# A change to a kernel

A Trainium2 kernel in raw Bass. Each change is traced through the code before it is run; then its result is given, and at the end why.

## The inputs

From the reference program:

~~~python
kernel_name = 'mk_vit_tower_postln_d2_tok_img256_r4_d77a67'
~~~

The reference program's inputs, by name, type and shape:

~~~text
x: float32 [8, 1, 1024, 64]
L0_tok_d_gamma_batched: float32 [1024, 1024]
L0_tok_Wq: float32 [64, 64]
L0_tok_bq: float32 [64]
L0_tok_Wk: float32 [64, 64]
L0_tok_bk: float32 [64]
L0_tok_Wv: float32 [64, 64]
L0_tok_bv: float32 [64]
L0_tok_Wo: float32 [64, 64]
L0_tok_bo: float32 [64]
L0_tok_prelu_a: float32 []
L0_attn_in_proj_w: float32 [256, 64]
L0_attn_conv_w: float32 [128, 1, 4]
L0_attn_conv_b: float32 [128]
L0_attn_sel_w: float32 [48, 128]
L0_attn_dt_w: float32 [128, 16]
L0_attn_dt_b: float32 [128]
L0_attn_A: float32 [128, 16]
L0_attn_D_param: float32 [128]
L0_attn_out_w: float32 [64, 128]
L0_ffn_gate_w: float32 [64, 16]
L0_ffn_gate_b: float32 [16]
L0_ffn_w1: float32 [16, 64, 128]
L0_ffn_w2: float32 [16, 64, 128]
L0_ffn_w3: float32 [16, 128, 64]
L1_attn_w_qkv: float32 [192, 64]
L1_attn_w_proj: float32 [64, 64]
L1_attn_b_proj: float32 [64]
L1_attn_rel_bias: float32 [127]
L1_ffn_route_id: int32 [64]
L1_ffn_Wi: float32 [128, 64]
L1_ffn_bi: float32 [128]
L1_ffn_Wr: float32 [2, 16, 128, 128]
L1_ffn_br: float32 [2, 16, 128]
L1_ffn_Ws: float32 [2, 1, 128, 128]
L1_ffn_bs: float32 [2, 1, 128]
L1_ffn_Wo: float32 [64, 128]
L1_ffn_bo: float32 [64]
~~~

## The kernel

This version passes the check below. Parts that the changes do not touch are left out, as marked.

~~~python
from contextlib import ExitStack
import numpy as np
import concourse.bass as bass
from concourse import mybir
F32 = mybir.dt.float32
BF16 = mybir.dt.bfloat16
I32 = mybir.dt.int32
ALU = mybir.AluOpType
ACT = mybir.ActivationFunctionType
AX = mybir.AxisListType
P = 128
B, T, D = 8, 1024, 64
PAIRS = B // 2
NT = T // P
CH = 512
NC = T // CH
NCH = 256
NN = T // NCH
E = 128
NS = 16
NX = 16
HID = 128
WS, H, HD = 64, 8, 8
NW = T // WS
LAYERS = 2
K_SPLIT = 3
EPS = 1e-5
SUM_STEPS = 6
WCOL = HID + 1
PER = dict(
    x_loaded=16, w_routed=16 * LAYERS * 2 * NT, stored=16,
    q_ps=NC, k_ps=NC, vw_ps=2, qk_sb=2 * NC, vw_sb=2, scores=2 * NT, masked=2 * NT, retained=2 * NT * NC,
    y_pos=2 * NC, y_neg=2 * NC, h0_ready=2 * NC, taps_ready=4,
    xin_ps=2, z_ps=2, z_ready=2, xc_ready=2, sel_ps=2, dt_ps=2, sel_hi=2, sel_split=2,
    dt_read=2, dt_ln=2, dt_ready=1, dt_late=1, u_ready=1, u_late=1,
    b_ps=2 * NS, c_ps=2 * NS, dA_ready=2 * NS, c_sb=2 * NS, dbu_ready=2 * NS, scanned=2 * NS, hc_ready=2 * NS + 1,
    y_summed=2 * NS + 1, y_copied=1, y_read=1 + NC, gated_y=1 + NC,
    logit_ps=1, x_high=NN, x_rest=NN, x_low=1, x_split=1, x_split_low=1, x_split_g1=1, top_diff=1, top_exp=1, hh_ps=4 * NX, silu_ready=4 * NX, hidden=4 * NX, expert_ps=4 * NX,
    gated=4 * NX, summed=4 * (NX - 1),
    q_zero=2, aq_ps=NC, ak_ps=NC, av_ps=2, k_copied=NC, q_blocks=2 * NC, k_blocks=NC * K_SPLIT, k_blocks_dve=NC * (H - K_SPLIT), v_blocks=4, att_ps=NW, biased=NW, row_max=NW,
    shifted=NW, att_exp=NW, probT_ps=NW, probT_sb=NW, pv_ps=NW, normed=NW, outT_ps=NW // 2, outT_sb=NW // 2,
    proj_ps=NW // 2,
    f_in_ps=2, f0_first=1, f0_second=1, l0_ps=2, l1_ps=2, l0_first=1, l0_second=1, l1_first=1, l1_second=1,
    r_ready=3 * NC, squared=4 * NN, var_ps=4 * NN, rstd=4 * NN, h_ready=4 * NN,
)
def build_tower(nc, i, out):
    with ExitStack() as ctx:
        def sb(name, shape, dt=F32):
            return ctx.enter_context(nc.sbuf_tensor(name, shape, dt))
        sem = {n: ctx.enter_context(nc.semaphore(n)) for n in PER}
        loaded = ctx.enter_context(nc.semaphore("loaded"))
        zeroed = ctx.enter_context(nc.semaphore("zeroed"))
        fold_ps = ctx.enter_context(nc.semaphore("fold_ps"))
        fold_sb = ctx.enter_context(nc.semaphore("fold_sb"))
        mix_loaded = ctx.enter_context(nc.semaphore("mix_loaded"))
        decay_loaded = [ctx.enter_context(nc.semaphore(f"decay_loaded{s}")) for s in range(NT)]
        table_loaded = ctx.enter_context(nc.semaphore("table_loaded"))
        w12_loaded = ctx.enter_context(nc.semaphore("w12_loaded"))
        w12_split = ctx.enter_context(nc.semaphore("w12_split"))
        padded = ctx.enter_context(nc.semaphore("padded"))
        conv_folded = ctx.enter_context(nc.semaphore("conv_folded"))
        out_centred = ctx.enter_context(nc.semaphore("out_centred"))
        shared_ready = ctx.enter_context(nc.semaphore("shared_ready"))
        table_ready = ctx.enter_context(nc.semaphore("table_ready"))
        dve_chain = ctx.enter_context(nc.semaphore("dve_chain"))
        act_chain = ctx.enter_context(nc.semaphore("act_chain"))
        pair_done = ctx.enter_context(nc.semaphore("pair_done"))
# ... lines 68 to 94 left out
        table_dram = nc.dram_tensor("routed_table", (P, LAYERS, NX, WCOL), F32, kind="Internal").ap()
# ... lines 96 to 103 left out
        VEC = {n: k for k, n in enumerate(i["vec_names"])}
        def v(name, k=0):
            return vec[:, VEC[name] + k:VEC[name] + k + 1]
        vo_row = sb("vo_row", [P, P])
        gate_row = rows[:, 0:NX]
        rel_row = rows[:, NX:NX + WS]
        bc = sb("bc", [P, 2, T], BF16)
        xT = bc[:, :, :].bitcast(F32).rearrange("p a b -> p (a b)")
        even, odd = sb("h_even", [P, T]), sb("h_odd", [P, T])
        h = [even, odd, even, odd, even]
        work = sb("work", [P, 4 * T + 32])
        y_sum = work[:, 0:T]
        k_sb = work[:, 0:T]
        sq, rs = [work[:, k * T:(k + 1) * T] for k in (1, 2)]
        y_tok = work[:, 3 * T:4 * T].rearrange("p (t g d) -> p t g d", t=NT, g=2)
        taps = sb("taps", [P, 2, T + 3])
        xc = sb("xc", [P, 2, T])
        zs = sb("zs", [P, 2, T])
        steps = sb("steps", [P, LAYERS * 2 * NT * WCOL])
        dt = steps[:, 0:2 * T].rearrange("p (g t) -> p g t", g=2)
        u = steps[:, 2 * T:4 * T].rearrange("p (g t) -> p g t", g=2)
        scratch = sb("scratch", [P, 12, T])
        qk = dt
        vw = xc[:, 0, :].rearrange("p (a b) -> p a b", a=NT)
        y_pos, y_neg = zs[:, 0, :], zs[:, 1, :]
        w_ring = steps[:, :].rearrange("p (l g t c) -> p l g t c", l=LAYERS, g=2, t=NT)
        table = work[:, 0:LAYERS * NX * WCOL].rearrange("p (l e c) -> p l e c", l=LAYERS, e=NX)
        wsT = scratch[:, 6, 0:LAYERS * HID].rearrange("p (l c) -> p l c", l=LAYERS)
        in_src = scratch[:, 10, 0:E]
        out_sum = scratch[:, 7, 0:(NX + 4) * D // 2].rearrange("p (a b) -> p a b", a=NX + 4)
        w12 = [u, scratch[:, 8:10]]
        x_a = xc[:, 0, :].bitcast(BF16).rearrange("p (g t) -> p g t", g=2)
        x_b = xc[:, 1, :].bitcast(BF16).rearrange("p (g t) -> p g t", g=2)
        x_part = zs[:, 0, :].bitcast(BF16).rearrange("p (k t) -> p k t", k=2)
        x_left = zs[:, 1, :]
        logits, logits2, hit, pick1, pick2, gates = [
            scratch[:, 8 + k // 4, (k % 4) * 256:(k % 4 + 1) * 256].rearrange("p (g e) -> p g e", e=NX)
            for k in range(6)]
        m1 = sb("m1", [P, NT * 2])
        m2 = sb("m2", [P, NT * 2])
        mo = sb("mo", [P, NT * 2])
        g1 = sb("g1", [P, NT * 2])
        g2 = sb("g2", [P, NT * 2])
        acc = y_tok
        vb = sb("vb", [P, NW, H // 2, 2, 2, HD + 1])
        qb = scratch[:, 8:10].rearrange("p a (w q) -> p (a w) q", q=P)
        rmax = sb("rmax", [P, 2, H])
        rsum = sb("rsum", [P, 2, H])
        ps = ctx.enter_context(nc.psum_tensor("ps", [P, 8, CH], F32))
        def banks(k, n=2):
            return ps[:, k:k + n, :].rearrange("p a b -> p (a b)")
        block = ctx.enter_context(nc.Block())
        def att_bias(w):
            return sq[:, (w % 2) * CH:(w % 2 + 1) * CH]
        def att_shift(w):
            return rs[:, (w % 2) * CH:(w % 2 + 1) * CH]
        def att_prob(w):
            return xc[:, 0, (w % 2) * CH:(w % 2 + 1) * CH]
        def att_probT(w):
            return zs[:, 0, (w % 2) * CH:(w % 2 + 1) * CH]
        def att_out(m):
            return xc[:, 1, (m % 2) * P:(m % 2 + 1) * P]
        def att_outT(m):
            return zs[:, 1, (m % 2) * P:(m % 2 + 1) * P]
        kb = scratch[:, 0:8].rearrange("p a (w h k) -> p (a w) h k", w=2, h=H)
        def dA_slot(k):
            return scratch[:, k % 2]
        def dbu_slot(k):
            return scratch[:, 2 + k % 2]
        def c_slot(k):
            return scratch[:, 4 + k % 2]
        def hs_slot(k):
            return scratch[:, 6 + k % 3]
        def hc_slot(k):
            return scratch[:, 9 + k % 3]
        def dt_pos(g):
            return rs if g else scratch[:, 4]
        def dt_neg(g):
            return sq if g else scratch[:, 2]
        def gated_out(k):
            return scratch[:, 6 + k % 2, 0:4 * D].rearrange("p (a b) -> p a b", a=4)
        def ffn_in(l, g):
            return scratch[:, 2 * l + g]
        SEL_BANK, DT_BANK = (0, 6), (2, 4)
        RES_BANK = (0, 0, 6, 4)
        VAR_BANKS = ((2, 3, 4, 5), (2, 3, 4, 5), (0, 1, 2, 3), (6, 7, 2, 3))
        def norm_chunk(bank, c):
            return banks(bank)[:, c * NCH:(c + 1) * NCH]
        def res_bias(k):
            return (None, None, out_bias[:, 0:1], out_bias[:, 1:2])[k]
        R_COUNT = (0, NC, 2 * NC, 2 * NC)
        def at(pair, name, n):
            return pair * PER[name] + n
        def link(e, chain, per_pair, pair, count, ins):
            count[0] += 1
            ins.then_inc(chain, 1)
            e.wait_ge(chain, pair * per_pair + count[0])
        @block.sync
        def _(sp):
            sp.wait_ge(zeroed, 1)
            for dst, src in [(wq_bd[0:D, 0:D], i["wq"]), (wq_bd[D:P, D:P], i["wq"]),
                             (wk_bd[0:D, 0:D], i["wk"]), (wk_bd[D:P, D:P], i["wk"]),
                             (vec[:, :], i["vec"]), (rows[:, :], i["rows"]),
                             (wvT[:, :], i["wvT"]), (wo_tok[:, :], i["wo_tok"]),
                             (sel_dt[:, :], i["sel_dt"]), (dt_wT[:, :], i["dt_wT"]), (consts[:, :], i["consts"])]:
                sp.dma_start(dst, src).then_inc(mix_loaded, 16)
            sp.dma_start(xT[:, :], i["x_first"]).then_inc(sem["x_loaded"], 16)
            sp.wait_ge(zeroed, 2)
            for s in range(NT):
                sp.dma_start(decayT[:, s, :], i["decayT"][:, s, :]).then_inc(decay_loaded[s], 16)
            for dst, src in [
                (in_src[0:D, :], i["in_xT"]), (in_src[D:P, :], i["in_xT"]), (in_x[:, :, :, :], i["taps"]), (in_z[0:D, 0, :], i["in_zT"]), (in_z[D:P, 1, :], i["in_zT"]), (selT[:, :], i["selT"]),
                (pick[:, :], i["pick"]), (out_wT, i["out_wT"]), (w3, i["w3"]),
                (foT, i["foT"]), (fiT[0:D, 0, :], i["fiT"]), (fiT[D:P, 1, :], i["fiT"]),
                (gate_bd[0:D, 0:NX], i["gate_w"]), (gate_bd[D:P, NX:2 * NX], i["gate_w"]),
                (aq_bd[0:D, 0:D], i["aqT"]), (aq_bd[D:P, D:P], i["aqT"]),
                (ak_bd[0:D, 0:D], i["akT"]), (ak_bd[D:P, D:P], i["akT"]),
                (av_bd[0:D, 0:D], i["avT"]), (av_bd[D:P, D:P], i["avT"]),
                (projT[0:D, 0, :], i["projT"]), (projT[D:P, 1, :], i["projT"]), (route[:, :], i["route"]),
            ]:
                sp.dma_start(dst, src).then_inc(loaded, 16)
            sp.wait_ge(table_ready, LAYERS)
            sp.dma_start(table_dram, table).then_inc(sem["stored"], 16)
            def move(pair, more):
                sp.wait_ge(sem["h_ready"], at(pair, "h_ready", NN))
                sp.wait_ge(sem["stored"], 16)
                if more:
                    sp.dma_start(xT[:, :], i["x_next"][:, bass.ts(pair, T)]).then_inc(sem["x_loaded"], 16)
                for g in range(2):
                    for j in range(NT):
                        expert = sp.value_load(route[:, bass.ds(pair * (2 * NT) + (g * NT + j), 1)],
                                               min_val=0, max_val=NX - 1)
                        for l in range(LAYERS):
                            sp.dma_start(w_ring[:, l, g, j, :], table_dram[:, l, bass.ds(expert, 1), :])\
                              .then_inc(sem["w_routed"], 16)
                sp.wait_ge(sem["h_ready"], at(pair, "h_ready", 4 * NN))
                sp.dma_start(out[:, bass.ts(pair, T)], h[4][:, :]).then_inc(sem["stored"], 16)
            with sp.Fori(0, PAIRS - 1) as pair:
                move(pair, True)
            move(PAIRS - 1, False)
            sp.wait_ge(sem["stored"], 16 * (PAIRS + 1))
        @block.gpsimd
        def _(pool):
# ... lines 247 to 260 left out
            for l in range(LAYERS):
                pool.tensor_tensor(wsT[:, l, :], wsT[:, l, :], ident, ALU.add).then_inc(shared_ready, 1)
            pool.wait_ge(mix_loaded, 16 * MIX_LOADS)
            pool.wait_ge(shared_ready, LAYERS)
            for l in range(LAYERS):
                t = table[:, l, :, 0:HID]
                pool.tensor_tensor(t, t, wsT[:, l, :].unsqueeze(1).to_broadcast([P, NX, HID]), ALU.add)
                t = table[:, l, :, HID]
                pool.tensor_scalar(t, t, v("bs", l), None, ALU.add).then_inc(table_ready, 1)
            pool.wait_ge(loaded, 16 * LOADS)
            pool.tensor_tensor(in_x[:, :, :, :].rearrange("p a b e -> p (a b) e"),
                               in_x[:, :, :, :].rearrange("p a b e -> p (a b) e"),
                               in_src[:, :].unsqueeze(1).to_broadcast([P, 4, E]), ALU.mult).then_inc(conv_folded, 1)
            half = D // 2
            pool.tensor_tensor(out_sum, to_model[:, :, 0:half], to_model[:, :, half:D],
                               ALU.add).then_inc(out_centred, 1)
            for k in range(1, SUM_STEPS):
                half //= 2
                pool.wait_ge(out_centred, k)
                pool.tensor_tensor(out_sum[:, :, 0:half], out_sum[:, :, 0:half], out_sum[:, :, half:2 * half],
                                   ALU.add).then_inc(out_centred, 1)
            pool.wait_ge(out_centred, SUM_STEPS)
            pool.tensor_scalar(out_sum[:, :, 0], out_sum[:, :, 0], 1.0 / D, 1.0, ALU.mult, ALU.mult)\
# ... lines 284 to 290 left out
            for m in range(2):
                w = w12[m].rearrange("p a b -> p (a b)").rearrange("p (e c) -> p e c", e=NX)
                left = scratch[:, 10:12].rearrange("p a b -> p (a b)").rearrange("p (e c) -> p e c", e=NX)
                pool.tensor_scalar(w_a[:, m], w, 1.0, 1.0, ALU.mult, ALU.mult).then_inc(w12_split, 1)
                pool.wait_ge(w12_split, 5 * m + 1)
# ... lines 296 to 305 left out
            with pool.Fori(0, PAIRS) as pair:
                for g in range(2):
                    for n in range(NS):
                        k = g * NS + n
                        if k == 4:
                            pool.wait_ge(sem["dt_ln"], at(pair, "dt_ln", 2))
                            pool.tensor_tensor(dt[:, 1, :], dt_pos(1), dt_neg(1), ALU.add).then_inc(sem["dt_late"], 1)
                            pool.wait_ge(sem["dt_late"], at(pair, "dt_late", 1))
                            pool.tensor_tensor(u[:, 1, :], dt[:, 1, :], xc[:, 1, :],
                                               ALU.mult).then_inc(sem["u_late"], 1)
                        pool.wait_ge(sem["scanned"], at(pair, "scanned", k + 1))
# ... lines 317 to 321 left out
                for c in range(NC):
                    cols = slice(c * CH, (c + 1) * CH)
                    pool.tensor_tensor(hc_slot(k)[:, cols], hs_slot(k)[:, cols], c_slot(k)[:, cols],
                                       ALU.mult).then_inc(sem["hc_ready"], 1)
                own, other = slice(D, P), slice(0, D)
                pool.wait_ge(sem["x_low"], at(pair, "x_low", 1))
                pool.tensor_tensor(x_b[D:P, 0, :], x_left[0:D], x_part[0:D, 1, :],
# ... lines 329 to 336 left out
                for k in range(4, 4 * NX):
# ... lines 338 to 341 left out
                    a = acc[:, 4 * c:4 * c + 4, g, :]
                    pool.tensor_tensor(a, a, gated_out(k), ALU.add).then_inc(sem["summed"], 1)
                for w in range(NW):
                    pool.wait_ge(sem["row_max"], at(pair, "row_max", w + 1))
# ... lines 346 to 353 left out
        def _(pe):
# ... lines 355 to 360 left out
            with pe.Fori(0, PAIRS) as pair:
                mm = pe.matmul
                def norm(k):
                    for c in range(NN):
                        pe.wait_ge(sem["squared"], at(pair, "squared", NN * k + c + 1))
                        mm(ps[:, VAR_BANKS[k][c], 0:NCH], average, sq[:, c * NCH:(c + 1) * NCH], start=True, stop=True)\
                            .then_inc(sem["var_ps"], 1)
                pe.wait_ge(sem["x_loaded"], at(pair, "x_loaded", 16))
                for c in range(NC):
                    mm(ps[:, c, :], wq_bd[:, :], xT[:, c * CH:(c + 1) * CH], start=True, stop=True)\
                        .then_inc(sem["q_ps"], 1)
                pe.wait_ge(pair_done, pair + 1)
                for c in range(NC):
                    mm(ps[:, 2 + c, :], wk_bd[:, :], xT[:, c * CH:(c + 1) * CH], start=True, stop=True)\
                        .then_inc(sem["k_ps"], 1)
                pe.wait_ge(fold_sb, 1)
                for t in range(NT):
                    m = mm(ps[:, 6 + t // 4, (t % 4) * P:(t % 4 + 1) * P], xT[:, t * P:(t + 1) * P], wvo_bd[:, :],
                           start=True, stop=True)
                    if t % 4 == 3:
                        m.then_inc(sem["vw_ps"], 1)
                def scores(k):
                    g, s = divmod(k, NT)
                    half = slice(D * g, D * g + D)
                    pe.wait_ge(sem["qk_sb"], at(pair, "qk_sb", 2 * NC))
                    if k >= 2:
                        pe.wait_ge(sem["masked"], at(pair, "masked", k - 1))
                    for c in range(NC):
                        m = mm(ps[:, 2 * (k % 2) + c, :], qk[half, 1, s * P:(s + 1) * P],
                               qk[half, 0, c * CH:(c + 1) * CH], start=True, stop=True)
                    m.then_inc(sem["scores"], 1)
                scores(0)
                for k in range(2 * NT):
                    g, s = divmod(k, NT)
                    half = slice(D * g, D * g + D)
                    if k + 1 < 2 * NT:
                        scores(k + 1)
                    pe.wait_ge(sem["masked"], at(pair, "masked", k + 1))
                    pe.wait_ge(sem["vw_sb"], at(pair, "vw_sb", 2))
                    for c in range(NC):
                        m = mm(ps[half, 4 + c, :], vw[:, s, half], scratch[:, k % 4, c * CH:(c + 1) * CH],
                               start=(s == 0), stop=(s == NT - 1))
                        m.then_inc(sem["retained"], 1)
                pe.wait_ge(loaded, 16 * LOADS)
                pe.wait_ge(conv_folded, 1)
                for g in range(2):
                    pe.wait_ge(sem["taps_ready"], at(pair, "taps_ready", 2 * g + 2))
                    for c in range(NC):
                        for lag in range(2):
                            m = mm(ps[:, 2 * g + c, :], in_x[:, g, lag, :],
                                   taps[:, g, c * CH + 3 - 2 * lag:c * CH + 3 - 2 * lag + CH],
# ... lines 412 to 430 left out
                def spread_b(k):
                    g, n = divmod(k, NS)
                    pe.wait_ge(sem["sel_split"], at(pair, "sel_split", 1 + g))
                    pe.wait_ge(sem["dt_read"], at(pair, "dt_read", 1))
                    if k >= 2:
                        pe.wait_ge(sem["dbu_ready"], at(pair, "dbu_ready", k - 1))
                    for c in range(NC):
                        m = mm(ps[:, 2 * (k % 2) + c, :], pick[:, n:n + 1].to_broadcast([P, P]),
                               bc[:, g, c * CH:(c + 1) * CH], start=True, stop=True)
                    m.then_inc(sem["b_ps"], 1)
                def spread_c(k):
                    g, n = divmod(k, NS)
                    if k == 0:
                        pe.wait_ge(sem["dt_read"], at(pair, "dt_read", 2))
                    if k:
                        pe.wait_ge(sem["c_sb"], at(pair, "c_sb", k))
                    for c in range(NC):
                        m = mm(ps[:, 4 + c, :], pick[:, NS + n:NS + n + 1].to_broadcast([P, P]),
                               bc[:, g, c * CH:(c + 1) * CH], start=True, stop=True)
                    m.then_inc(sem["c_ps"], 1)
# ... lines 451 to 464 left out
                LAG = 2
# ... lines 466 to 492 left out
                def hidden(k):
# ... lines 494 to 497 left out
                    if k >= 2:
                        pe.wait_ge(sem["hidden"], at(pair, "hidden", k - 1))
                    cols = slice(c * CH, (c + 1) * CH)
                    for m in range(2):
                        for part, (w, x) in enumerate(((w_a, x_a), (w_b, x_a), (w_c[g], x_b))):
# ... lines 503 to 509 left out
                for k in range(4 * NX):
# ... lines 511 to 516 left out
                    for t in range(4):
                        m = mm(ps[:, 4 + k % 2, t * D:(t + 1) * D],
                               scratch[:, 3 + k % 3, t * P:(t + 1) * P], w3[:, e, :], start=True, stop=True)
                    m.then_inc(sem["expert_ps"], 1)
                for c in range(NC):
# ... lines 522 to 537 left out
                def att_scores(w):
                    c = w // (NW // NC)
                    pe.wait_ge(sem["q_blocks"], at(pair, "q_blocks", 2 * NC if w else 2))
                    pe.wait_ge(sem["q_zero"], at(pair, "q_zero", 2))
                    pe.wait_ge(sem["k_blocks"], at(pair, "k_blocks", K_SPLIT * (c + 1)))
                    pe.wait_ge(sem["k_blocks_dve"], at(pair, "k_blocks_dve", (H - K_SPLIT) * (c + 1)))
                    if w >= 2:
                        pe.wait_ge(sem["biased"], at(pair, "biased", w - 1))
                    mm(ps[:, w % 2, :], qb[:, w, :], kb[:, w].rearrange("p a b -> p (a b)"), start=True, stop=True)\
                        .then_inc(sem["att_ps"], 1)
                def att_turn(w):
                    if w == 1:
                        pe.wait_ge(sem["k_blocks"], at(pair, "k_blocks", 2 * K_SPLIT))
                    pe.wait_ge(sem["att_exp"], at(pair, "att_exp", w + 1))
                    if w >= 2:
                        pe.wait_ge(sem["probT_sb"], at(pair, "probT_sb", w - 1))
                    for hp in range(H // 2):
                        m = pe.transpose(ps[:, 2 + w % 2, hp * P:(hp + 1) * P],
                                         att_prob(w)[:, hp * P:(hp + 1) * P], ident)
                    m.then_inc(sem["probT_ps"], 1)
                def att_values(w):
                    m2_, ww = divmod(w, 2)
                    pe.wait_ge(sem["probT_sb"], at(pair, "probT_sb", w + 1))
                    pe.wait_ge(sem["v_blocks"], at(pair, "v_blocks", 4))
                    if m2_ >= 2 and ww == 0:
                        pe.wait_ge(sem["outT_sb"], at(pair, "outT_sb", m2_ - 1))
                    o = ps[:, 4 + m2_ % 2, ww * 144:(ww + 1) * 144].rearrange("p (g hp r) -> p g hp r", g=2, hp=H // 2)
                    for hp in range(H // 2):
                        m = mm(o[:, :, hp, :], att_probT(w)[:, hp * P:(hp + 1) * P],
                               vb[:, w, hp].rearrange("p g a b -> p g (a b)"), start=True, stop=True)
                    m.then_inc(sem["pv_ps"], 1)
                def att_out_turn(m_):
                    pe.wait_ge(sem["normed"], at(pair, "normed", 2 * m_ + 2))
                    pe.transpose(ps[:, 4 + m_ % 2, 3 * P:4 * P], att_out(m_), ident).then_inc(sem["outT_ps"], 1)
                def att_proj(m_):
                    pe.wait_ge(sem["outT_sb"], at(pair, "outT_sb", m_ + 1))
                    for ww in range(2):
                        col = (2 * m_ + ww) * WS
                        for g in range(2):
                            m = mm(ps[D * g:D * g + D, 6 + col // CH, col % CH:col % CH + WS], projT[:, ww, :],
                                   att_outT(m_)[:, g * WS:(g + 1) * WS], start=False, stop=True,
                                   skip_group_check=True)
                    m.then_inc(sem["proj_ps"], 1)
# ... lines 581 to 620 left out
                for c in range(NC):
                    mm(ps[:, 4 + c, :], ident, h[3][:, c * CH:(c + 1) * CH], start=True, stop=True)
                pe.wait_ge(sem["l1_first"], at(pair, "l1_first", 1))
                pe.wait_ge(sem["l1_second"], at(pair, "l1_second", 1))
                for c in range(NC):
# ... lines 626 to 631 left out
        def _(act):
# ... lines 633 to 635 left out
            for m, name in enumerate(("w1", "w2")):
                for a in range(2):
                    act.dma_start(w12[m][D * a:D * a + D], i[name]).then_inc(w12_loaded, 16)
            act.wait_ge(fold_ps, 1)
            count, per = [0], ACT_CHAIN
# ... lines 641 to 643 left out
                act.activation(vo_row[:, g * D:(g + 1) * D], ps[:, 5, 0:D], ACT.Copy)
            act.activation(out_bias[:, :], ps[:, 6, 0:2], ACT.Copy)
            act.activation(w_dt[:, :], ps[:, 7, 0:E], ACT.Copy).then_inc(fold_sb, 1)
            with act.Fori(0, PAIRS) as pair:
                count[0] = 0
                def then(ins):
                    link(act, act_chain, per, pair, count, ins)
                def norm(k):
                    for c in range(NN):
                        act.wait_ge(sem["proj_ps" if k == 2 else "r_ready"],
                                    at(pair, "proj_ps", NW // 2) if k == 2 else
                                    at(pair, "r_ready", R_COUNT[k] + c // (NN // NC) + 1))
                        act.activation(sq[:, c * NCH:(c + 1) * NCH], norm_chunk(RES_BANK[k], c), ACT.Square,
                                       bias=res_bias(k) if k >= 2 else 0.0).then_inc(sem["squared"], 1)
                    for c in range(NN):
                        cols = slice(c * NCH, (c + 1) * NCH)
                        act.wait_ge(sem["var_ps"], at(pair, "var_ps", NN * k + c + 1))
                        then(act.activation(rs[:, cols], ps[:, VAR_BANKS[k][c], 0:NCH], ACT.Ln, bias=v("eps")))
                        act.activation(rs[:, cols], rs[:, cols], ACT.Exp, scale=-0.5).then_inc(sem["rstd"], 1)
                for c in range(NC):
                    act.wait_ge(sem["q_ps"], at(pair, "q_ps", c + 1))
                    act.activation(qk[:, 0, c * CH:(c + 1) * CH], ps[:, c, :], ACT.Identity, bias=v("bq"))\
                       .then_inc(sem["qk_sb"], 1)
                for c in range(NC):
                    act.wait_ge(sem["k_ps"], at(pair, "k_ps", c + 1))
                    act.activation(qk[:, 1, c * CH:(c + 1) * CH], ps[:, 2 + c, :], ACT.Identity, bias=v("bk"))\
                       .then_inc(sem["qk_sb"], 1)
                for g in range(2):
                    half = slice(D * g, D * g + D)
                    for c in range(NC):
                        act.wait_ge(sem["retained"], at(pair, "retained", NC * ((g + 1) * NT - 1) + c + 1))
                        act.activation(y_pos[half, c * CH:(c + 1) * CH], ps[half, 4 + c, :], ACT.Relu,
                                       bias=v("bo_tok")[half]).then_inc(sem["y_pos"], 1)
                for g in range(2):
                    act.wait_ge(sem["xin_ps"], at(pair, "xin_ps", g + 1))
                    act.activation(xc[:, g, :], banks(2 * g), ACT.Silu, bias=v("conv_b")).then_inc(sem["xc_ready"], 1)
                for g in range(2):
                    act.wait_ge(sem["z_ps"], at(pair, "z_ps", g + 1))
                    act.activation(zs[:, g, :], banks(4 + 2 * g), ACT.Silu).then_inc(sem["z_ready"], 1)
                act.preload_act_table_set("natural_log_exp_and_others")
                act.wait_ge(w12_split, 10)
                def first_parts(g):
                    act.wait_ge(sem["sel_ps"], at(pair, "sel_ps", g + 1))
                    act.activation(bc[:, g, :], banks(SEL_BANK[g]), ACT.Copy).then_inc(sem["sel_hi"], 1)
                def read_dt(g):
                    act.wait_ge(sem["dt_ps"], at(pair, "dt_ps", g + 1))
                    act.activation(dt_pos(g), banks(DT_BANK[g]), ACT.Relu, bias=v("dt_b"))
                    act.activation(dt_neg(g), banks(DT_BANK[g]), ACT.Abs, bias=v("dt_b")).then_inc(sem["dt_read"], 1)
                def log_dt(g):
                    act.wait_ge(sem["dt_read"], at(pair, "dt_read", g + 1))
                    then(act.activation(dt_neg(g), dt_neg(g), ACT.Exp, scale=-1.0))
                    act.activation(dt_neg(g), dt_neg(g), ACT.Ln, bias=v("one")).then_inc(sem["dt_ln"], 1)
                def decay(k):
                    if k >= 2:
                        act.wait_ge(sem["scanned"], at(pair, "scanned", k - 1))
                    name = "dt_late" if k >= NS else "dt_ready"
                    act.wait_ge(sem[name], at(pair, name, 1))
                    act.activation(dA_slot(k), dt[:, k // NS, :], ACT.Exp, scale=v("A", k % NS))\
                       .then_inc(sem["dA_ready"], 1)
                def copy_c(k):
                    act.wait_ge(sem["c_ps"], at(pair, "c_ps", k + 1))
                    if k >= 2:
                        act.wait_ge(sem["hc_ready"], at(pair, "hc_ready", k - 1))
                    act.activation(c_slot(k), banks(4), ACT.Copy).then_inc(sem["c_sb"], 1)
# ... lines 708 to 731 left out
                for k in range(4 * NX):
                    act.wait_ge(sem["hh_ps"], at(pair, "hh_ps", k + 1))
                    if k >= 2:
                        act.wait_ge(sem["hidden"], at(pair, "hidden", k - 1))
                    act.activation(scratch[:, k % 2, 0:CH], ps[:, k % 2, :], ACT.Silu).then_inc(sem["silu_ready"], 1)
                act.preload_act_table_set("natural_log_exp_and_others")
                norm(1)
                def q_blocks(c):
                    act.wait_ge(sem["aq_ps"], at(pair, "aq_ps", c + 1))
                    for g in range(2):
                        half = slice(D * g, D * g + D)
                        act.activation(qb[half, NW // NC * c:NW // NC * (c + 1), D * g:D * g + WS],
                                       ps[half, c, :].rearrange("p (a b) -> p a b", b=WS), ACT.Copy,
                                       scale=float(HD) ** -0.5).then_inc(sem["q_blocks"], 1)
                for c in range(NC):
# ... lines 747 to 768 left out
                    if s >= 3 and (s - 3) % 2 == 0 and (s - 3) // 2 < NW // 2:
                        m_ = (s - 3) // 2
                        act.wait_ge(sem["outT_ps"], at(pair, "outT_ps", m_ + 1))
                        if m_ >= 2:
                            act.wait_ge(sem["proj_ps"], at(pair, "proj_ps", m_ - 1))
                        act.activation(att_outT(m_), ps[:, 4 + m_ % 2, 3 * P:4 * P], ACT.Copy)\
                           .then_inc(sem["outT_sb"], 1)
                norm(2)
                act.wait_ge(sem["f_in_ps"], at(pair, "f_in_ps", 1))
                act.activation(ffn_in(0, 0), banks(0), ACT.Relu, bias=v("bi")).then_inc(sem["f0_first"], 1)
                for l in range(LAYERS):
                    act.wait_ge(sem["l0_ps" if l == 0 else "l1_ps"], at(pair, "l0_ps" if l == 0 else "l1_ps", 1))
                    for t in range(NT):
                        m = act.activation(ffn_in(l + 1, 0)[:, t * P:(t + 1) * P],
                                           ps[:, (4 if l == 0 else 0) + t // 4, (t % 4) * P:(t % 4 + 1) * P],
                                           ACT.Relu, bias=w_ring[:, l, 0, t, HID:HID + 1])
                    m.then_inc(sem["l0_first" if l == 0 else "l1_first"], 1)
                norm(3)
                assert count[0] == per, count[0]
        @block.vector
        def _(dve):
            dve.wait_ge(padded, 1)
            for a in range(2):
                dve.memset(vb[D * a:D * a + D, :, :, :, a, HD:HD + 1], 1.0)
            dve.memset(m1[:, :], 0.0).then_inc(pair_done, 1)
            dve.wait_ge(mix_loaded, 16 * MIX_LOADS)
            with dve.Fori(0, PAIRS) as pair:
                count, per = [0], DVE_CHAIN
                def then(ins):
                    link(dve, dve_chain, per, pair, count, ins)
                def norm(k):
                    for c in range(NN):
                        cols = slice(c * NCH, (c + 1) * NCH)
                        r = norm_chunk(RES_BANK[k], c)
                        dve.wait_ge(sem["rstd"], at(pair, "rstd", NN * k + c + 1))
                        if k >= 2:
                            dve.scalar_tensor_tensor(out=h[k + 1][:, cols], in0=r, scalar=res_bias(k), in1=rs[:, cols],
                                                     op0=ALU.add, op1=ALU.mult).then_inc(sem["h_ready"], 1)
                        else:
                            dve.tensor_tensor(h[k + 1][:, cols], r, rs[:, cols], ALU.mult)\
                               .then_inc(sem["h_ready"], 1)
                        if k == 0:
                            if c:
                                rest(c - 1)
                            dve.wait_ge(sem["h_ready"], at(pair, "h_ready", c + 1))
                            dve.tensor_copy(x_part[:, 0, cols], h[1][:, cols]).then_inc(sem["x_high"], 1)
                    if k == 0:
                        rest(NN - 1)
                        dve.wait_ge(sem["x_rest"], at(pair, "x_rest", NN))
                        dve.tensor_copy(x_part[:, 1, :], x_left).then_inc(sem["x_low"], 1)
                def rest(c):
                    cols = slice(c * NCH, (c + 1) * NCH)
                    dve.wait_ge(sem["x_high"], at(pair, "x_high", c + 1))
                    dve.tensor_tensor(x_left[:, cols], h[1][:, cols], x_part[:, 0, cols],
                                      ALU.subtract).then_inc(sem["x_rest"], 1)
                for c in range(2):
                    dve.wait_ge(sem["vw_ps"], at(pair, "vw_ps", c + 1))
                    dve.tensor_tensor(vw[:, 4 * c:4 * c + 4, :], ps[:, 6 + c, :].rearrange("p (a b) -> p a b", a=4),
                                      vo_row[:, :].unsqueeze(1).to_broadcast([P, 4, P]), ALU.add)\
                       .then_inc(sem["vw_sb"], 1)
                def shrink(g):
                    half = slice(D * g, D * g + D)
                    for c in range(NC):
                        cols = slice(c * CH, (c + 1) * CH)
                        dve.wait_ge(sem["y_pos"], at(pair, "y_pos", NC * g + c + 1))
                        dve.tensor_scalar(y_neg[half, cols], ps[half, 4 + c, :], v("bo_tok")[half], 0.0,
                                          ALU.add, ALU.min).then_inc(sem["y_neg"], 1)
                        dve.wait_ge(sem["y_neg"], at(pair, "y_neg", NC * g + c + 1))
                        if g == 0 and c == 0:
                            dve.wait_ge(sem["stored"], at(pair, "stored", 16))
                        dve.scalar_tensor_tensor(out=h[0][half, cols], in0=y_neg[half, cols], scalar=v("prelu")[half],
                                                 in1=y_pos[half, cols], op0=ALU.mult, op1=ALU.add)\
                           .then_inc(sem["h0_ready"], 1)
                def shift_taps(g):
                    own, other = slice(D * g, D * g + D), slice(D * (1 - g), D * (1 - g) + D)
                    dve.wait_ge(sem["h0_ready"], at(pair, "h0_ready", NC * (g + 1)))
                    dve.tensor_copy(taps[own, g, 3:3 + T], h[0][own, :]).then_inc(sem["taps_ready"], 1)
                    dve.tensor_copy(taps[other, g, 4:3 + T], h[0][own, 0:T - 1]).then_inc(sem["taps_ready"], 1)
                for k in range(2 * NT):
                    dve.wait_ge(decay_loaded[k % NT], 16)
                    dve.wait_ge(sem["scores"], at(pair, "scores", k + 1))
                    if k == NT + 2:
                        shrink(0)
                        shift_taps(0)
                    if k >= 4:
                        dve.wait_ge(sem["retained"], at(pair, "retained", NC * (k - 3)))
                    dve.tensor_tensor(scratch[:, k % 4], banks(2 * (k % 2)), decayT[:, k % NT, :], ALU.mult)\
                       .then_inc(sem["masked"], 1)
                shrink(1)
                shift_taps(1)
                def split_low(g):
                    dve.wait_ge(sem["sel_hi"], at(pair, "sel_hi", g + 1))
                    left = scratch[:, 6 + 4 * g]
                    then(dve.tensor_tensor(left[D:P], banks(SEL_BANK[g])[D:P], bc[D:P, g, :], ALU.subtract))
                    then(dve.tensor_copy(bc[D:P, g, :], left[D:P]))
                    dve.tensor_tensor(bc[96:P, g, :], left[96:P], bc[96:P, g, :], ALU.subtract)\
                       .then_inc(sem["sel_split"], 1)
# ... lines 866 to 868 left out
                dve.wait_ge(sem["dt_ln"], at(pair, "dt_ln", 1))
                dve.tensor_tensor(dt[:, 0, :], dt_pos(0), dt_neg(0), ALU.add).then_inc(sem["dt_ready"], 1)
                dve.wait_ge(sem["dt_ready"], at(pair, "dt_ready", 1))
                dve.tensor_tensor(u[:, 0, :], dt[:, 0, :], xc[:, 0, :], ALU.mult).then_inc(sem["u_ready"], 1)
                dve.wait_ge(sem["u_ready"], at(pair, "u_ready", 1))
                def drive(k):
                    dve.wait_ge(sem["b_ps"], at(pair, "b_ps", k + 1))
                    if k >= 2:
                        dve.wait_ge(sem["scanned"], at(pair, "scanned", k - 1))
                    if k == NS:
                        dve.wait_ge(sem["u_late"], at(pair, "u_late", 1))
                    dve.tensor_tensor(dbu_slot(k), u[:, k // NS, :], banks(2 * (k % 2)), ALU.mult)\
                       .then_inc(sem["dbu_ready"], 1)
                drive(0)
                for k in range(2 * NS):
# ... lines 884 to 890 left out
                    dve.tensor_tensor_scan(hs_slot(k), dA_slot(k), dbu_slot(k), 0.0,
                                           ALU.mult, ALU.add).then_inc(sem["scanned"], 1)
                    if k == 0:
                        split_low(1)
                    if k == NS + 4:
                        dve.wait_ge(sem["y_copied"], at(pair, "y_copied", 1))
                        dve.scalar_tensor_tensor(out=u[:, 0, :], in0=xc[:, 0, :], scalar=v("D"), in1=y_sum,
                                                 op0=ALU.mult, op1=ALU.add).then_inc(sem["y_read"], 1)
                        dve.wait_ge(sem["y_read"], at(pair, "y_read", 1))
                        dve.tensor_tensor(u[:, 0, :], u[:, 0, :], zs[:, 0, :], ALU.mult).then_inc(sem["gated_y"], 1)
                for c in range(NC):
                    cols = slice(c * CH, (c + 1) * CH)
                    dve.wait_ge(sem["y_summed"], at(pair, "y_summed", 2 * NS + c))
                    dve.scalar_tensor_tensor(out=u[:, 1, cols], in0=xc[:, 1, cols], scalar=v("D"),
                                             in1=ps[:, 6 + c, :], op0=ALU.mult, op1=ALU.add).then_inc(sem["y_read"], 1)
                    dve.wait_ge(sem["y_read"], at(pair, "y_read", 2 + c))
                    dve.tensor_tensor(u[:, 1, cols], u[:, 1, cols], zs[:, 1, cols], ALU.mult)\
# ... lines 908 to 910 left out
                G = NT * 2
                def wide(t):
                    return t[:, :].unsqueeze(2).to_broadcast([P, G, NX])
                order_b = order.unsqueeze(1).to_broadcast([P, G, NX])
                then(dve.tensor_tensor(logits[:, :, :], ps[:, 6, 0:G * NX].rearrange("p (a b) -> p a b", a=G),
                                       gate_row.unsqueeze(1).to_broadcast([P, G, NX]), ALU.add))
                then(dve.tensor_reduce(m1[:, :], logits[:, :, :], AX.X, ALU.max))
                then(dve.tensor_tensor(hit[:, :, :], logits[:, :, :], wide(m1), ALU.is_equal))
# ... lines 919 to 921 left out
                then(dve.scalar_tensor_tensor(out=logits2[:, :, :], in0=pick1[:, :, :], scalar=-3.0e38,
                                              in1=logits[:, :, :], op0=ALU.mult, op1=ALU.add))
                then(dve.tensor_reduce(m2[:, :], logits2[:, :, :], AX.X, ALU.max))
                then(dve.tensor_tensor(g2[:, :], m2[:, :], m1[:, :], ALU.subtract))
# ... lines 926 to 930 left out
                def multiply(k):
                    dve.wait_ge(sem["silu_ready"], at(pair, "silu_ready", k + 1))
                    if k >= 3:
                        dve.wait_ge(sem["expert_ps"], at(pair, "expert_ps", k - 2))
                    dve.tensor_tensor(scratch[:, 3 + k % 3, 0:CH], scratch[:, k % 2, 0:CH], ps[:, 2 + k % 2, :],
                                      ALU.mult).then_inc(sem["hidden"], 1)
                multiply(0)
                dve.wait_ge(sem["top_exp"], at(pair, "top_exp", 1))
                then(dve.tensor_scalar(g1[:, :], g2[:, :], 1.0, None, ALU.add))
                then(dve.reciprocal(g1[:, :], g1[:, :]))
                then(dve.tensor_tensor(g2[:, :], g2[:, :], g1[:, :], ALU.mult))
                then(dve.tensor_tensor(pick1[:, :, :], pick1[:, :, :], wide(g1), ALU.mult))
                then(dve.tensor_tensor(pick2[:, :, :], pick2[:, :, :], wide(g2), ALU.mult))
                then(dve.tensor_tensor(gates[:, :, :], pick1[:, :, :], pick2[:, :, :], ALU.add))
                gates_v = gates[:, :, :].rearrange("p (t g) e -> p t g e", g=2)
                def gate(k):
                    e, gc = divmod(k, 4)
                    g, c = divmod(gc, NC)
                    dve.wait_ge(sem["expert_ps"], at(pair, "expert_ps", k + 1))
                    if k >= 6:
                        dve.wait_ge(sem["summed"], at(pair, "summed", k - 5))
                    dve.tensor_tensor(gated_out(k) if e else acc[:, 4 * c:4 * c + 4, g, :],
                                      ps[:, 4 + k % 2, 0:4 * D].rearrange("p (a b) -> p a b", a=4),
                                      gates_v[:, 4 * c:4 * c + 4, g, e:e + 1].to_broadcast([P, 4, D]),
                                      ALU.mult).then_inc(sem["gated"], 1)
# ... lines 956 to 963 left out
                def k_blocks(c):
                    dve.wait_ge(sem["k_copied"], at(pair, "k_copied", c + 1))
                    for hh in range(K_SPLIT, H):
                        dve.tensor_scalar(kb[:, NW // NC * c:NW // NC * (c + 1), hh, :],
                                          k_sb[:, c * CH:(c + 1) * CH].rearrange("p (a b) -> p a b", b=WS),
                                          head_mask[:, hh:hh + 1], None, ALU.mult).then_inc(sem["k_blocks_dve"], 1)
                k_blocks(0)
                def att_norm(m_):
# ... lines 972 to 975 left out
                    for g in range(2):
                        half = slice(D * g, D * g + D)
                        m = dve.reciprocal(rsum[half, :, :], o[half, :, g, :, HD])
                        if g:
                            then(m)
                    for g in range(2):
                        half = slice(D * g, D * g + D)
                        dve.tensor_tensor(att_out(m_)[half].rearrange("p (w h d) -> p w h d", w=2, h=H),
                                          o[half, :, g, :, 0:HD],
                                          rsum[half, :, :].unsqueeze(3).to_broadcast([D, 2, H, HD]), ALU.mult)\
                           .then_inc(sem["normed"], 1)
                for s in range(NW + 4):
                    if s < NW:
# ... lines 989 to 992 left out
                        dve.tensor_tensor(t1, ps[:, s % 2, :].rearrange("p (a b) -> p a b", a=H),
                                          rel_row.unsqueeze(1).to_broadcast([P, H, WS]), ALU.add)\
                           .then_inc(sem["biased"], 1)
                        dve.wait_ge(sem["biased"], at(pair, "biased", s + 1))
                        dve.tensor_reduce(rmax[:, s % 2, :], t1, AX.X, ALU.max).then_inc(sem["row_max"], 1)
                    if s == 0:
                        k_blocks(1)
                    if s == 1:
                        dve.wait_ge(sem["av_ps"], at(pair, "av_ps", 2))
                        av = banks(4).rearrange("p (w g hp d) -> p w g hp d", w=NW, g=2, hp=H // 2)
                        for a in range(2):
                            half = slice(D * a, D * a + D)
                            for g in range(2):
                                dve.tensor_copy(vb[half, :, :, g, a, 0:HD], av[half, :, g, :, :]).then_inc(sem["v_blocks"], 1)
                    if s >= 4 and (s - 4) % 2 == 0 and (s - 4) // 2 < NW // 2:
                        att_norm((s - 4) // 2)
                norm(2)
                dve.wait_ge(sem["f_in_ps"], at(pair, "f_in_ps", 2))
                dve.tensor_scalar(ffn_in(0, 1), banks(2), v("bi"), 0.0, ALU.add, ALU.max).then_inc(sem["f0_second"], 1)
                for l in range(LAYERS):
                    dve.wait_ge(sem["l0_ps" if l == 0 else "l1_ps"], at(pair, "l0_ps" if l == 0 else "l1_ps", 2))
                    for t in range(NT):
                        m = dve.tensor_scalar(ffn_in(l + 1, 1)[:, t * P:(t + 1) * P],
                                              ps[:, (6 if l == 0 else 2) + t // 4, (t % 4) * P:(t % 4 + 1) * P],
                                              w_ring[:, l, 1, t, HID:HID + 1], 0.0, ALU.add, ALU.max)
                    m.then_inc(sem["l0_second" if l == 0 else "l1_second"], 1)
                norm(3)
                dve.memset(m1[:, :], 0.0).then_inc(pair_done, 1)
                assert count[0] == per, count[0]
MIX_LOADS = 11
LOADS = 23
ACT_CHAIN = 18
DVE_CHAIN = 31
def kernel(**a):
    import ml_dtypes
    import numpy as _np
    import concourse.bacc as _bacc
    from concourse import mybir as _mybir
    from concourse.bass_utils import run_bass_kernel_spmd as _run
    a = {k: _np.asarray(x) for k, x in a.items()}
    f32 = _np.float32
    def col(x):
        x = x.reshape(-1)
        return _np.concatenate([x] * (P // x.size)).reshape(P, 1)
    vecs = dict(
        bq=col(a["L0_tok_bq"]), bk=col(a["L0_tok_bk"]), bv=col(a["L0_tok_bv"]),
        prelu=_np.broadcast_to(a["L0_tok_prelu_a"], (P, 1)), bo_tok=col(a["L0_tok_bo"]),
        conv_b=col(a["L0_attn_conv_b"]), dt_b=col(a["L0_attn_dt_b"]), A=a["L0_attn_A"], D=col(a["L0_attn_D_param"]),
# ... lines 1041 to 1051 left out
    part = _np.arange(P)
    same = (part[:, None] // D == part[None, :] // D).astype(f32)
    head = (part[:, None] % D // HD == _np.arange(H)[None, :]).astype(f32)
    consts = _np.concatenate([
        _np.eye(P, dtype=f32), _np.eye(P, dtype=f32) - same / D, same / D, head,
# ... lines 1057 to 1069 left out
    wr = a["L1_ffn_Wr"].transpose(3, 0, 1, 2)
    br = a["L1_ffn_br"].transpose(2, 0, 1)[..., None]
    xT = a["x"].reshape(2, PAIRS, T, D).transpose(0, 3, 1, 2).reshape(P, PAIRS * T)
    arrays = dict(
# ... lines 1074 to 1089 left out
    for name, x in arrays.items():
        x = _np.ascontiguousarray(x)
        maps[f"in_{name}"] = x
        ins[name] = nc.dram_tensor(f"in_{name}", x.shape, _mybir.dt.from_np(x.dtype), kind="ExternalInput").ap()
    ins["vec_names"] = names
    out = nc.dram_tensor("out_0", (P, PAIRS * T), F32, kind="ExternalOutput").ap()
# ... lines 1096 to 1100 left out
~~~

## The check

Each version is built for the chip and then run in the instruction-level simulator with its race detector on. The run must end, and the outputs must be finite and agree with the reference within bounds. A version can fail by a data race, a semaphore race, a deadlock, NaN or inf, wrong values, a read of memory that it has not written, or a refusal by the build. The simulator fills memory that was never written with NaN and refuses most reads of bytes that still belong to an earlier tile.

## Change 1, to the kernel above

~~~diff
--- before.py
+++ after.py
@@ -29,7 +29,7 @@
 WCOL = HID + 1
 PER = dict(
     x_loaded=16, w_routed=16 * LAYERS * 2 * NT, stored=16,
-    q_ps=NC, k_ps=NC, vw_ps=2, qk_sb=2 * NC, vw_sb=2, scores=2 * NT, masked=2 * NT, retained=2 * NT * NC,
+    q_ps=NC, k_ps=NC, vw_ps=2, qk_sb=2 * NC, k_late=NC, k_zero=2, vw_sb=2, scores=2 * NT, masked=2 * NT, retained=2 * NT * NC,
     y_pos=2 * NC, y_neg=2 * NC, h0_ready=2 * NC, taps_ready=4,
     xin_ps=2, z_ps=2, z_ready=2, xc_ready=2, sel_ps=2, dt_ps=2, sel_hi=2, sel_split=2,
     dt_read=2, dt_ln=2, dt_ready=1, dt_late=1, u_ready=1, u_late=1,
@@ -123,7 +123,8 @@
         dt = steps[:, 0:2 * T].rearrange("p (g t) -> p g t", g=2)
         u = steps[:, 2 * T:4 * T].rearrange("p (g t) -> p g t", g=2)
         scratch = sb("scratch", [P, 12, T])
-        qk = dt
+        q_tok = steps[:, 0:T]
+        k_tok = [steps[:, (1 + g) * T:(2 + g) * T] for g in range(2)]
         vw = xc[:, 0, :].rearrange("p (a b) -> p a b", a=NT)
         y_pos, y_neg = zs[:, 0, :], zs[:, 1, :]
         w_ring = steps[:, :].rearrange("p (l g t c) -> p l g t c", l=LAYERS, g=2, t=NT)
@@ -381,13 +382,14 @@
                         m.then_inc(sem["vw_ps"], 1)
                 def scores(k):
                     g, s = divmod(k, NT)
-                    half = slice(D * g, D * g + D)
                     pe.wait_ge(sem["qk_sb"], at(pair, "qk_sb", 2 * NC))
+                    pe.wait_ge(sem["k_late"], at(pair, "k_late", NC))
+                    pe.wait_ge(sem["k_zero"], at(pair, "k_zero", 2))
                     if k >= 2:
                         pe.wait_ge(sem["masked"], at(pair, "masked", k - 1))
                     for c in range(NC):
-                        m = mm(ps[:, 2 * (k % 2) + c, :], qk[half, 1, s * P:(s + 1) * P],
-                               qk[half, 0, c * CH:(c + 1) * CH], start=True, stop=True)
+                        m = mm(ps[:, 2 * (k % 2) + c, :], k_tok[g][:, s * P:(s + 1) * P],
+                               q_tok[:, c * CH:(c + 1) * CH], start=True, stop=True)
                     m.then_inc(sem["scores"], 1)
                 scores(0)
                 for k in range(2 * NT):
@@ -662,11 +664,11 @@
                         act.activation(rs[:, cols], rs[:, cols], ACT.Exp, scale=-0.5).then_inc(sem["rstd"], 1)
                 for c in range(NC):
                     act.wait_ge(sem["q_ps"], at(pair, "q_ps", c + 1))
-                    act.activation(qk[:, 0, c * CH:(c + 1) * CH], ps[:, c, :], ACT.Identity, bias=v("bq"))\
+                    act.activation(q_tok[:, c * CH:(c + 1) * CH], ps[:, c, :], ACT.Identity, bias=v("bq"))\
                        .then_inc(sem["qk_sb"], 1)
                 for c in range(NC):
                     act.wait_ge(sem["k_ps"], at(pair, "k_ps", c + 1))
-                    act.activation(qk[:, 1, c * CH:(c + 1) * CH], ps[:, 2 + c, :], ACT.Identity, bias=v("bk"))\
+                    act.activation(k_tok[0][0:D, c * CH:(c + 1) * CH], ps[0:D, 2 + c, :], ACT.Identity, bias=v("bk")[0:D])\
                        .then_inc(sem["qk_sb"], 1)
                 for g in range(2):
                     half = slice(D * g, D * g + D)
@@ -787,9 +789,13 @@
                 assert count[0] == per, count[0]
         @block.vector
         def _(dve):
+            def clear_k():
+                for g in range(2):
+                    dve.memset(k_tok[g][D * (1 - g):D * (1 - g) + D, :], 0.0).then_inc(sem["k_zero"], 1)
             dve.wait_ge(padded, 1)
             for a in range(2):
                 dve.memset(vb[D * a:D * a + D, :, :, :, a, HD:HD + 1], 1.0)
+            clear_k()
             dve.memset(m1[:, :], 0.0).then_inc(pair_done, 1)
             dve.wait_ge(mix_loaded, 16 * MIX_LOADS)
             with dve.Fori(0, PAIRS) as pair:
@@ -821,6 +827,10 @@
                     dve.wait_ge(sem["x_high"], at(pair, "x_high", c + 1))
                     dve.tensor_tensor(x_left[:, cols], h[1][:, cols], x_part[:, 0, cols],
                                       ALU.subtract).then_inc(sem["x_rest"], 1)
+                for c in range(NC):
+                    dve.wait_ge(sem["k_ps"], at(pair, "k_ps", c + 1))
+                    dve.tensor_scalar(k_tok[1][D:P, c * CH:(c + 1) * CH], ps[D:P, 2 + c, :], v("bk")[D:P], None,
+                                      ALU.add).then_inc(sem["k_late"], 1)
                 for c in range(2):
                     dve.wait_ge(sem["vw_ps"], at(pair, "vw_ps", c + 1))
                     dve.tensor_tensor(vw[:, 4 * c:4 * c + 4, :], ps[:, 6 + c, :].rearrange("p (a b) -> p a b", a=4),
@@ -1016,6 +1026,8 @@
                                               ps[:, (6 if l == 0 else 2) + t // 4, (t % 4) * P:(t % 4 + 1) * P],
                                               w_ring[:, l, 1, t, HID:HID + 1], 0.0, ALU.add, ALU.max)
                     m.then_inc(sem["l0_second" if l == 0 else "l1_second"], 1)
+                dve.wait_ge(sem["l1_first"], at(pair, "l1_first", 1))
+                clear_k()
                 norm(3)
                 dve.memset(m1[:, :], 0.0).then_inc(pair_done, 1)
                 assert count[0] == per, count[0]
~~~

### Trace

1. The diff in order.
   - `PER` gains `k_late=NC` (2) and `k_zero=2`.
   - `qk = dt` becomes `q_tok = steps[:, 0:T]` and `k_tok[g] = steps[:, (1 + g) * T:(2 + g) * T]`.
   - PE `scores` adds waits on `k_late` and `k_zero`. It contracts over 128 partitions of `k_tok[g]` and `q_tok`.
   - ACT writes q to `q_tok`, and the k of group 0 to `k_tok[0][0:D]` from `ps[0:D, 2 + c]`.
   - DVE gains `clear_k()` before the loop, again near the end of each trip after a wait on `l1_first`, and a `tensor_scalar` pair that writes `k_tok[1][D:P]` from `ps[D:P, 2 + c]`.

2. Columns of `steps`. The width is 2 * 2 * 8 * 129 = 4128. `q_tok` is 0:1024, `k_tok[0]` is 1024:2048 and `k_tok[1]` is 2048:3072. The old `qk = dt` covered 0:2048 only. `u = steps[:, 2 * T:4 * T]` is 2048:4096, so `k_tok[1]` is the bytes of `u[:, 0, :]`. No allocation grows.

3. Is the masking arithmetic right? For g=0, `k_tok[0]` holds k in partitions 0:64 and zero in 64:128. For g=1, `k_tok[1]` holds k in 64:128 and zero in 0:64. `clear_k` with g=0 clears `[64:128]`, and with g=1 clears `[0:64]`. The products with all 128 rows of `q_tok` then equal the old half contractions. The algebra holds.

4. Semaphore counts. `k_zero`: two increments before the loop, two per trip. In trip 0 the PE waits for 2, in trip 1 for 4 (2 + 2 from the end of trip 0), in trip 3 for 8. These are met. The final trip's extra two are waited on by nobody. `k_late`: two per trip, waits 2, 4, 6, 8. `qk_sb` still gets 2 * NC = 4 per trip, from ACT alone. All three have one incrementing engine. The new bare increments are not `then` calls, so `DVE_CHAIN` = 31 stays.

5. Could the new waits deadlock? The DVE's k copy waits for `k_ps`, which the PE raises after `pair_done` >= pair + 1. `clear_k` and the `m1` memset that raises `pair_done` come earlier on DVE. `scores(0)` follows the `k_ps` and vw matmuls in PE order. The end wait, `l1_first` at 1, is raised by ACT before its `norm(3)`, and ACT needs only `l1_ps` for it. No cycle appears.

6. PSUM use. ACT reads `ps[0:D, 2 + c]`, quadrants 0 and 1 of banks 2 and 3, while DVE reads `ps[D:P, 2 + c]`, quadrants 2 and 3. The Trainium skill's PSUM page says that different quadrants of one bank may be accessed at the same time, collisions being per bank and quadrant. The next writer of banks 2 and 3 is `scores(1)`, behind `qk_sb` at 4 and `k_late` at 2. The DVE operand has one PSUM input, and its fp32 output goes to SBUF with `v("bk")[D:P]` starting on the same partition. `vec` is covered by `mix_loaded`. Legal.

7. End-of-trip clear against the weight ring. `w_ring` blocks start at 0, 1032, 2064 and 3096, so 1024:3072 touches l0 g0's tail, l0 g1 and most of l1 g0. ACT reads its bias columns for l=0 and l=1 before `l1_first`. DVE's own l=0 bias reads are behind `l1_ps` at 2 through `l0_second`, for which the PE waits before its last layer's matmuls of group 1; its l=1 bias columns, from 3096, lie outside the clear. The PE reads of the last layer's weights precede `l1_ps` at 2, which DVE waited on in the l=1 trip, matmuls finishing in order. `w_routed` DMAs must have landed for those reads (the PE waits for them are left out). The next refill waits on `h_ready` at NN of the next trip, well after scores. This clear closes.

8. Between trips, who else writes `u`? DVE's `u[:, 0]` product and pool's `u[:, 1]` product come after all scores through `dt_ready`. In trip 0 what matters is the contents of `u` before that. The search for the name finds `w12 = [u, scratch[:, 8:10]]`.

9. ACT at setup issues `act.dma_start(w12[m][D * a:D * a + D], i[name]).then_inc(w12_loaded, 16)`. For m=0, a=0 this writes partitions 0:64 of `steps` 2048:4096; for a=1, partitions 64:128. The pool later reads `w12[0]` in `pool.tensor_scalar(w_a[:, m], w, ...)` and raises `w12_split`. So 2048:3072 is live from that load until the pool's split of m=0 is over.

10. Does a line order DVE's first `clear_k()` with it? The memset of `k_tok[1][0:64]` covers partitions 0:64, columns 2048:3072, and the only DVE wait ahead is `dve.wait_ge(padded, 1)`. There is no wait on `w12_loaded` or `w12_split`. The increment of `padded` is left out, as are the lines before ACT's DMAs, so an order through them cannot be fully excluded. Were the memset before the DMA, w1 would overwrite the zeros; between DMA and split, w1 would be zeroed. Only a `padded` raised after the split would save it.

11. Is such a late `padded` plausible from printed lines? ACT's `act.wait_ge(w12_split, 10)` stands just before the first dt and scratch writes of each trip. DVE's later writes of `u` reach the split through ACT's `dt_ln`. If `padded` already followed the splits, that gate would add nothing, since `pair_done` follows `padded` and gates the PE. The printed code thus treats the splits as able to run on into trip 0.

12. The second write: DVE's `k_tok[1][D:P, ...]` in trip 0, columns 2048:3072, partitions 64:128. It waits on `k_ps` 1 and 2, which depend on `x_loaded`, `pair_done` and `mix_loaded`-type setup. ACT's gate on `w12_split` at 10 stands much later than the scores. The pool must first do the table sums, wait for all 23 `loaded` DMAs and run the six-step centring before it splits. Nothing printed orders this write after the a=1 DMA write or the pool's read. The old code put that k at 1024:2048, clear of `u`.

13. Forecast. Certain on the printed lines: the new DVE writes into `steps` 2048:3072 in setup and trip 0 have no edge to the w1 DMA into `u` or to the pool's read of it. The race detector should report this first. Wrong values would follow from a spoilt w1 or from nonzero rows in `k_tok[1]`, but rank behind it. The end-of-trip clear and the PSUM split closed. A data race is expected.

Verdict before the run: it fails with a data race (chance of passing: 5 in 100).

### Result

The version failed with a data race.

~~~text
RaceCondition: Single-core race (core 0)
WRITE(steps) without proper synchronization with prior op WRITE(steps) which is DVE instruction #4, but this WRITE is only synchronized with DVE instructions through #0. The current op is SDMA packets on HWDGE queue of Activation (qActDynamicHW) engines 0,1,2,3,4,5,6,7,8,9,10,11,12,13,14,15 (#2 on engine 0).
Prior Instruction I-5009 : DVE Memset out=[dt.float32@steps_set+2048:[[4128, 64], [1, 1024]]] mode=Const constant=0  update:S[k_zero]++1
Current Instruction I-3933 : ACT DMACopy out=[dt.float32@steps_set+2048:[[4128, 64], [1, 2048]]] in=[dt.float32@in_w1_set:[[2048, 64], [1, 2048]]] queue=qActDynamicHW mode=Copy oob_is_err=True cce_op=AluOpType.bypass single_packet=False ant_dge_precooked=False  update:S[w12_loaded]+=16
~~~

## Trying a fix

Step 10 found this fault: DVE's memset I-5009 clears steps+2048 with no order to Activation's load of in_w1_set, I-3933; step 12 names its companion. Moving k_tok[1] to xc[:, 1, :], off w12[0], cures both and adds no wait.

~~~diff
--- before.py
+++ after.py
@@ -125,5 +125,5 @@
         scratch = sb("scratch", [P, 12, T])
         q_tok = steps[:, 0:T]
-        k_tok = [steps[:, (1 + g) * T:(2 + g) * T] for g in range(2)]
+        k_tok = [steps[:, T:2 * T], xc[:, 1, :]]
         vw = xc[:, 0, :].rearrange("p (a b) -> p a b", a=NT)
         y_pos, y_neg = zs[:, 0, :], zs[:, 1, :]
~~~

No printed setup line touches xc[:, 1, :]. Within a trip its next writer, ACT's second Silu, waits for xin_ps, behind all scores in PE order. Its last readers, the hidden matmuls and attention transposes, precede l1_ps, on which DVE waits before clear_k. vw uses only xc[:, 0, :]. Space and counts stay equal. A use of xc in left-out setup lines, or a second fault hidden so far, is the remaining risk; a pass is likely. Chance of passing: 86 in 100.

The patched version passed the check.

The run confirms that with `k_tok[1]` in `xc[:, 1, :]` the detector finds no race and the outputs agree; the patched version was not run on a chip. This is a cure: the memset and the k copy no longer share bytes with the w1 load, and no wait is added. It gives up `xc[:, 1, :]` as idle room during the scores. A DVE wait for `w12_split` at 10 before the first `clear_k()` is another place to mend, untested.

## Why change 1 failed

The rule comes from the message: an engine's write and a DMA's write that overlap need a synchronised order. Before the change `qk = dt` stayed in columns 0:2048 of `steps`, clear of `u`, so the protection was the placement and no wait.

A chip can be harmed too: the Trainium skill's page on SBUF describes separate DMA and engine ports, and its architecture page says that engines synchronise only through semaphores. If the zeros land after the load and before the pool's split, w1 is spoilt; if the DMA lands last, `k_tok[1]` holds weights in its zero half.

On a chip. Not run there.

The trace in hindsight. Steps 9 and 10 decided it, and they hold: they set the w1 load over `steps` 2048:4096 against a `clear_k()` with only `padded` ahead of it. One side remark is false: step 11 puts the `w12_split` gate before the first scratch writes of each trip, but DVE's masking has by then written `scratch[:, k % 4]`; the gate stands before ACT's own first scratch write of a trip. The forecast does not rest on it. Recounted: 2 * 2 * 8 * 129 = 4128, blocks of 1032, and `k_zero` waits of 2, 4 and 8 in trips 0, 1 and 3 all hold.

Step 10 left open an order through the unseen lines around `padded`; the message closes that for the DMA write. Step 11 was inference rather than proof. Step 12's second pair, the k copy against the load or the pool's read, is not named by the message, and the patched version no longer has it. Step 7 rested partly on PE waits that are left out; the patched version keeps its clear of `k_tok[0]`, and passed.

To carry over. When a view is widened or moved onto columns of a shared buffer, list every alias of those columns, setup-time DMA staging included, and find the chain of waits that orders each overlapping use against every new write, whether the write stands before the loop or inside a trip; where there is none, add one or choose bytes that do not overlap.
